# A change to a kernel

A Trainium2 kernel in Tile for eight cores. Each change is traced through the code before it is run; then its result is given, and at the end why.

## The inputs

From the reference program:

~~~python
kernel_name = 'mk_seq_postln_d1_jaxref_r4_c0cd9e'
~~~

The reference program's inputs, by name, type and shape, before any split over the cores:

~~~text
L0_attn_x: bfloat16 [8, 512, 256]
L0_attn_w_qkv: bfloat16 [768, 256]
L0_attn_w_proj: bfloat16 [256, 256]
L0_attn_q_norm_w: bfloat16 [16]
L0_attn_k_norm_w: bfloat16 [16]
L0_ffn_norm_weight: bfloat16 [256]
L0_ffn_router_w: bfloat16 [8, 256]
L0_ffn_sw1: bfloat16 [256, 1024]
L0_ffn_sb1: bfloat16 [1024]
L0_ffn_sw2: bfloat16 [1024, 256]
L0_ffn_sb2: bfloat16 [256]
L0_ffn_ew1: bfloat16 [8, 256, 1024]
L0_ffn_eb1: bfloat16 [8, 1024]
L0_ffn_ew2: bfloat16 [8, 1024, 256]
L0_ffn_eb2: bfloat16 [8, 256]
~~~

## The kernel

This version passes the check below.

~~~python
import ml_dtypes
import numpy as np
from concourse import mybir, bass
from concourse.libnrt import PhysicalAddress, get_dma_mask_from_physical, logical_to_physical_core_id
BF = mybir.dt.bfloat16
F32 = mybir.dt.float32
U32 = mybir.dt.uint32
ACT = mybir.ActivationFunctionType
ALU = mybir.AluOpType
AX = mybir.AxisListType
T = 512
D = 256
NH = 16
HD = 16
H = 1024
E = 8
NT = 4
C = 96
NC = E * C // 128
def input_shard_spec():
    return {"L0_attn_x": (("core_a", "core_b", "hbm"), None, None)}
def _consts():
    eye = np.eye(128)
    perm = np.zeros((128, 128))
    for f in range(128):
        i = f % 16
        if i < 8:
            perm[f + 8, f] = 1.0
        else:
            perm[f - 8, f] = 1.0
    p = np.arange(128)
    bones = (p[:, None] // 16 == p[None, :] // 16).astype(np.float64)
    upper = np.triu(np.ones((128, 128)), k=1)
    ones = np.ones((128, 128))
    sel = np.zeros((128, 256))
    for f in range(128):
        sel[f % 16, f] = 1.0
        sel[(f + 8) % 16, 128 + f] = 1.0
    iota = np.broadcast_to(np.arange(1, C + 1), (128, C))
    cb = np.concatenate([eye, perm, bones, upper, ones, sel, iota], axis=1)
    freqs = 32.0 ** (-np.arange(0, HD, 2, dtype=np.float64) / HD)
    ang = freqs[(p % 16) % 8][:, None] * np.arange(T)[None, :]
    cs = np.concatenate([np.cos(ang), np.sin(ang) * np.where(p % 16 < 8, -1.0, 1.0)[:, None]], axis=1)
    small = np.zeros((128, 16))
    small[:, 0] = 1e-6
    small[:, 1] = 1e-5
    small[:, 2] = 1e-13
    small[:, 3] = np.where((p // 16) % 2 == 0, 0.0, -30000.0)
    small[:, 4] = np.where((p // 16) % 2 == 1, 0.0, -30000.0)
    small[:, 8:16] = np.arange(8)[None, :]
    cf = np.concatenate([small, eye], axis=1)
    bf = ml_dtypes.bfloat16
    return cb.astype(bf), cs.astype(bf), np.ascontiguousarray(cf.astype(np.float32))
def kernel(tc, ins, outs):
    nc = tc.nc
    cb, cs, cf = _consts()
    cb_d = nc.inline_tensor(cb, name="const_b")
    cs_d = nc.inline_tensor(cs, name="const_cs")
    cf_d = nc.inline_tensor(cf, name="const_f")
    with tc.sbuf_pool(name="cst", bufs=1) as cst, tc.sbuf_pool(name="wk", bufs=2) as wk, tc.sbuf_pool(name="pp", bufs=4) as pp, tc.sbuf_pool(name="hp", bufs=6) as hp:
        body(nc, tc, ins, outs[0], (cb_d, cs_d, cf_d), cst, wk, pp, hp)
def drain(g):
    for _ in g:
        pass
def wait(n):
    for _ in range(n):
        yield
def body(nc, tc, ins, out, consts, cst, wk, pp, hp):
    pid = nc.sync.partition_id()
    nc.scalar.preload_act_table_set("natural_log_exp_and_others")
    cb = cst.tile([128, 896 + C], BF, name="cb")
    cs = cst.tile([128, 2, T], BF, name="cs")
    cf = cst.tile([128, 144], F32, name="cf")
    x_sb = cst.tile([128, NT, D], BF, name="x_sb")
    wqkv = cst.tile([128, 6, D], BF, name="wqkv")
    wproj = cst.tile([128, 2, D], BF, name="wproj")
    wcol = cst.tile([16, 2], BF, name="wcol")
    nwb = cst.tile([128, D], BF, name="nwb")
    nc.scalar.dma_start(out=wqkv[:], in_=ins["L0_attn_w_qkv"].rearrange("(n p) d -> p n d", p=128))
    nc.sync.dma_start(out=cb[:], in_=consts[0][:])
    nc.sync.dma_start(out=x_sb[:], in_=ins["L0_attn_x"][0].rearrange("(n p) d -> p n d", p=128))
    nc.sync.dma_start(out=cf[:], in_=consts[2][:])
    nc.sync.dma_start(out=wcol[:, 0:1], in_=ins["L0_attn_q_norm_w"][:].unsqueeze(1))
    nc.sync.dma_start(out=wcol[:, 1:2], in_=ins["L0_attn_k_norm_w"][:].unsqueeze(1))
    nc.sync.dma_start(out=cs[:].rearrange("p a t -> p (a t)"), in_=consts[1][:])
    nc.sync.dma_start(out=wproj[:], in_=ins["L0_attn_w_proj"].rearrange("(n p) d -> p n d", p=128))
    nc.sync.dma_start(out=nwb[:], in_=ins["L0_ffn_norm_weight"][:].unsqueeze(0).broadcast_to([128, D]))
    rw = cst.tile([E, D], BF, name="rw")
    nc.sync.dma_start(out=rw[:], in_=ins["L0_ffn_router_w"][:, :])
    bias1 = cst.tile([72, 128], BF, name="bias1")
    nc.sync.dma_start(out=bias1[0:64, :], in_=ins["L0_ffn_eb1"].rearrange("e (b p) -> (e b) p", p=128))
    nc.sync.dma_start(out=bias1[64:72, :], in_=ins["L0_ffn_sb1"].rearrange("(b p) -> b p", p=128))
    b2 = cst.tile([E + 1, D], BF, name="b2")
    nc.sync.dma_start(out=b2[0:E, :], in_=ins["L0_ffn_eb2"][:, :])
    nc.sync.dma_start(out=b2[E:E + 1, :], in_=ins["L0_ffn_sb2"][:].unsqueeze(0))
    w1 = []
    w2 = []
    for e in range(E + 1):
        w1.append(cst.tile([128, 2, H], BF, name=f"w1_{e}"))
        w2.append(cst.tile([128, 8, D], BF, name=f"w2_{e}"))
    for e in [E] + list(range(E)):
        s2 = ins["L0_ffn_sw2"] if e == E else ins["L0_ffn_ew2"][e]
        nc.sync.dma_start(out=w2[e][:], in_=s2.rearrange("(k p) h -> p k h", p=128))
    for e in [E] + list(range(E)):
        s1 = ins["L0_ffn_sw1"] if e == E else ins["L0_ffn_ew1"][e]
        nc.sync.dma_start(out=w1[e][:], in_=s1.rearrange("(k p) h -> p k h", p=128))
    ident = cb[:, 0:128]
    perm = cb[:, 128:256]
    bones = cb[:, 256:384]
    upper = cb[:, 384:512]
    ones = cb[:, 512:640]
    iotac = cb[:, 896:896 + C]
    iota8 = cf[:, 8:16]
    ident32 = cf[:, 16:144]
    eps_qk = cf[:, 0:1]
    eps_ln = cf[:, 1:2]
    eps2 = cf[:, 1:3]
    warm = cst.tile([128, 512], BF, name="warm")
    nc.vector.memset(warm[:], 1.0)
    vaug = cst.tile([128, NT, NH, 17], BF, name="vaug")
    nc.gpsimd.memset(vaug[:, :, :, 16:17], 1.0)
    comb = cst.tile([128, NT, E + 1], BF, name="comb")
    nc.gpsimd.memset(comb[:, :, E:E + 1], 1.0)
    xT = cst.tile([128, 2, T], BF, name="xT")
    wT = cst.tile([128, 2, 8, 128], BF, name="wT")
    wvT = cst.tile([128, 2, D], BF, name="wvT")
    wpT = cst.tile([128, 2, D], BF, name="wpT")
    qP = [cst.tile([128, 2, T], BF, name=f"qP{i}") for i in range(2)]
    kP = [cst.tile([128, 2, T], BF, name=f"kP{i}") for i in range(2)]
    rwT = cst.tile([128, 2, E], F32, name="rwT")
    b1T = cst.tile([128, 72], F32, name="b1T")
    nb1T = cst.tile([128, 72], F32, name="nb1T")
    bsel = cst.tile([128, E + 1, 8 * (E + 1) + 1], BF, name="bsel")
    nc.gpsimd.memset(bsel[:], 0.0)
    b2c = cst.tile([E + 1, D], BF, name="b2c")
    hT = cst.tile([128, 2, T], BF, name="hT")
    hn = cst.tile([128, NT, D], BF, name="hn")
    x1 = cst.tile([128, NT, D], F32, name="x1")
    rr1 = cst.tile([128, NT, 2], F32, name="rr1")
    mv = cst.tile([128, NT, 2], F32, name="mv")
    M = cst.tile([128, NT, E], BF, name="M")
    Dm = [cst.tile([128, E * C], BF, name=f"Dm{t}") for t in range(NT)]
    DT = [cst.tile([128, NC, 128], BF, name=f"DT{t}") for t in range(NT)]
    cT = cst.tile([E + 1, T], BF, name="cT")
    hS = cst.tile([128, 8, T], BF, name="hS")
    xg = [cst.tile([128, 2, E, C], BF, name=f"xg{i}") for i in range(2)]
    eo = [cst.tile([128, NC, D], BF, name=f"eo{i}") for i in range(2)]
    mine = [cst.tile([128, D], BF, name=f"mine{t}") for t in range(NT)]
    every = [cst.tile([128, 8, D], BF, name=f"every{t}") for t in range(NT)]
    with tc.psum_pool(name="psG", bufs=2) as psG, tc.psum_pool(name="psF", bufs=1) as psF:
        def gtile(shape, dt):
            return psG.tile(shape, dt, name="g")
        pools = {"f": psF, "e": psF}
        nf = [0]
        free_g = []
        def ftile(shape, dt=F32, fixed=False):
            nf[0] += not fixed
            if pools["f"] is psF or nf[0] % 4 == 0:
                return psF.tile(shape, dt, name="f")
            if nf[0] % 4 == 2 and free_g:
                return psG.tile(shape, dt, name="g")
            return pools["f"].tile(shape, dt, name="f")
        def etile(shape, dt=F32):
            return pools["e"].tile(shape, dt, name="f" if pools["e"] is psF else "e")
        po_now = []
        in_attn = []
        def dummy(n=1):
            for _ in range(n):
                nc.tensor.matmul(po_now[0][:, 272:512], lhsT=ident, rhs=warm[:, 0:240], start=True, stop=True)
        def front(psS):
            p = gtile([128, 512], F32)
            for i in range(8):
                nc.tensor.matmul(p[:], lhsT=warm[:, 0:128], rhs=warm[:], start=True, stop=True)
            ws = psS.tile([128, 2, 8, 128], BF, name="s")
            order = (0, 2, 1, 3)
            for half in range(2):
                for k in range(2):
                    for c in range(2):
                        n = order[2 * half + c]
                        src = wqkv[:, n, k * 128:(k + 1) * 128]
                        nc.tensor.transpose(ws[:, k, 4 * half + 2 * c, :], src, ident)
                        nc.tensor.matmul(ws[:, k, 4 * half + 2 * c + 1, :], lhsT=src, rhs=perm, is_transpose=True, start=True, stop=True)
                if half == 0:
                    nc.vector.tensor_copy(wT[:, :, 0:4, :], ws[:, :, 0:4, :])
                    for k in range(2):
                        p = ftile([128, T], BF)
                        for t in range(NT):
                            nc.tensor.transpose(p[:, t * 128:(t + 1) * 128], x_sb[:, t, k * 128:(k + 1) * 128], ident)
                        (nc.vector.tensor_copy if k else nc.scalar.copy)(xT[:, k, :], p[:])
                else:
                    nc.scalar.copy(wT[:, :, 4:8, :], ws[:, :, 4:8, :])
            p = gtile([128, 2, 2], F32)
            nc.tensor.matmul(p[:, 0, :], lhsT=cb[0:16, 640:768], rhs=wcol[:], start=True, stop=True)
            nc.tensor.matmul(p[:, 1, :], lhsT=cb[0:16, 768:896], rhs=wcol[:], start=True, stop=True)
            wf = cst.tile([128, 2, 2], F32, name="wf")
            nc.vector.tensor_copy(wf[:], p[:])
            dst = [(qP, 0, 0), (kP, 0, 1), (qP, 1, 0), (kP, 1, 1)]
            def vpart():
                p = gtile([128, 2, D], BF)
                for k in range(2):
                    for n in range(2):
                        nc.tensor.transpose(p[:, k, n * 128:(n + 1) * 128], wqkv[:, 4 + n, k * 128:(k + 1) * 128], ident)
                nc.vector.tensor_copy(wvT[:], p[:])
            def project(c):
                s = psS.tile([128, 2, 512], F32, name="s")
                for r in range(2):
                    for k in range(2):
                        nc.tensor.matmul(s[:, r, :], lhsT=wT[:, k, 2 * c + r, :], rhs=xT[:, k, :], start=(k == 0), stop=(k == 1))
                sq = wk.tile([128, 512], BF, name="sq")
                nc.scalar.activation(sq[:], s[:, 0, :], ACT.Square)
                return s, sq
            def values(t):
                pv = gtile([128, D], F32)
                for k in range(2):
                    nc.tensor.matmul(pv[:], lhsT=xT[:, k, t * 128:(t + 1) * 128], rhs=wvT[:, k, :], start=(k == 0), stop=(k == 1))
                nc.vector.tensor_copy(vaug[:, t, :, 0:16], pv[:].rearrange("p (h d) -> p h d", d=HD))
            def rotate(c, s, sq):
                outp, oc, wi = dst[c]
                pss = ftile([128, 512])
                nc.tensor.matmul(pss[:], lhsT=bones, rhs=sq[:], start=True, stop=True)
                ln = wk.tile([128, 512], F32, name="ln", bufs=1)
                nc.scalar.activation(ln[:], pss[:], ACT.Ln, bias=eps_qk, scale=1.0 / HD)
                rs = wk.tile([128, 2, 512], BF, name="rs")
                for par in range(2):
                    nc.scalar.activation(rs[:, par, :], ln[:], ACT.Exp, bias=cf[:, 3 + par:4 + par], scale=-0.5)
                t1 = wk.tile([128, 512], BF, name="t1")
                t2 = wk.tile([128, 512], BF, name="t2", bufs=1)
                nc.vector.scalar_tensor_tensor(t1[:], s[:, 0, :], wf[:, 0, wi:wi + 1], cs[:, 0, :], ALU.mult, ALU.mult)
                nc.vector.scalar_tensor_tensor(t2[:], s[:, 1, :], wf[:, 1, wi:wi + 1], cs[:, 1, :], ALU.mult, ALU.mult)
                nc.vector.tensor_tensor(t1[:], t1[:], t2[:], ALU.add)
                for par in range(2):
                    nc.vector.tensor_tensor(outp[par][:, oc, :], t1[:], rs[:, par, :], ALU.mult)
            pr = [project(0)]
            vpart()
            for c in range(4):
                if c < 3:
                    pr.append(project(c + 1))
                dummy(4)
                rotate(c, *pr[c])
                dummy(4)
                values(c)
                dummy(12 if c == 3 else 2)
        def small_weights():
            p = gtile([128, 2, D], BF)
            for k in range(2):
                for n in range(2):
                    nc.tensor.transpose(p[:, k, n * 128:(n + 1) * 128], wproj[:, n, k * 128:(k + 1) * 128], ident)
            nc.vector.tensor_copy(wpT[:], p[:])
            p = gtile([128, 2 * E + 72], BF)
            for k in range(2):
                nc.tensor.transpose(p[:, k * E:(k + 1) * E], rw[:, k * 128:(k + 1) * 128], ident[0:E, 0:E])
            nc.tensor.transpose(p[:, 2 * E:2 * E + 72], bias1[:], ident[0:72, 0:72])
            nc.vector.tensor_copy(b1T[:], p[:, 2 * E:2 * E + 72])
            nc.vector.tensor_scalar(nb1T[:], p[:, 2 * E:2 * E + 72], -1.0, None, ALU.mult)
            nc.vector.tensor_copy(bsel[:, :, 0:8 * (E + 1):E + 1], p[:, 2 * E:2 * E + 72].rearrange("p (e b) -> p e b", b=8))
            nc.vector.tensor_scalar(rwT[:].rearrange("p k e -> p (k e)"), p[:, 0:2 * E], -1.0, None, ALU.mult)
        ats = {}
        po_of = {}
        def steps_of(qt):
            nb = qt + 1
            if nb == 1:
                return [[[8 * c + 2 * j + par for c in range(2) for par in range(2)] for j in (j0, j0 + 2)] for j0 in range(2)]
            if nb == 2:
                return [[[8 * c + 2 * j + par for par in range(2)] for j in (j0, j0 + 2)] for c in range(2) for j0 in range(2)]
            return [[[8 * c + 2 * j + par] for j in (j0, j0 + 2)] for c in range(2) for j0 in range(2) for par in range(2)]
        def scores(qt, heads):
            qs = slice(qt * 128, (qt + 1) * 128)
            nb = qt + 1
            npk = len(heads[0])
            s = psS.tile([128, 2, 512], F32, name="s")
            P = pp.tile([128, 2, 4, 128], BF, name="P")
            for gi in range(npk):
                for kb in range(nb):
                    for bank in range(2):
                        i, c = heads[bank][gi] % 8, heads[bank][gi] // 8
                        j, par = i // 2, i % 2
                        b = gi * nb + kb
                        nc.tensor.matmul(s[:, bank, b * 128:(b + 1) * 128], lhsT=kP[par][32 * j:32 * j + 32, c, kb * 128:(kb + 1) * 128],
                                         rhs=qP[par][32 * j:32 * j + 32, c, qs], start=True, stop=True)
            w = npk * nb
            nc.scalar.activation(P[:, :, 0:w, :], s[:, :, 0:w * 128].rearrange("p a (b q) -> p a b q", q=128), ACT.Exp, scale=0.25)
            blk = P[:, :, qt:w:nb, :] if npk > 1 else P[:, :, qt, :]
            nc.gpsimd.affine_select(blk, blk, pattern=[[0, 2], [0, npk], [1, 128]] if npk > 1 else [[0, 2], [1, 128]], compare_op=ALU.is_ge, fill=0.0, base=0, channel_multiplier=-1)
            return P
        def pv(qt, heads, P, last):
            nb = qt + 1
            if qt not in po_of:
                po_of[qt] = po_now[0] = psO.tile([128, 512], F32, name="po")
            po = po_of[qt][:, 0:272].rearrange("p (h d) -> p h d", d=17)
            for bank in range(2):
                for gi, h in enumerate(heads[bank]):
                    for kb in range(nb):
                        nc.tensor.matmul(po[:, h, :], lhsT=P[:, bank, gi * nb + kb, :], rhs=vaug[:, kb, h, :], start=(kb == 0), stop=(kb == nb - 1))
            if last:
                with tc.high_priority():
                    rden = wk.tile([128, NH], F32, name="rden")
                    nc.vector.reciprocal(rden[:], po[:, :, 16])
                    at = wk.tile([128, NH, HD], BF, name="at")
                    nc.vector.tensor_tensor(at[:], po[:, :, 0:16], rden[:].unsqueeze(2).broadcast_to([128, NH, HD]), ALU.mult)
                ats[qt] = at
        def post(g, gaps):
            t0 = 2 * g
            tt = slice(t0, t0 + 2)
            ps = slice(g * 256, (g + 1) * 256)
            yield from wait(gaps[0])
            pt = gtile([128, 2, 2, 128], BF)
            for t in range(2):
                atf = ats[t0 + t][:].rearrange("p h d -> p (h d)")
                for k in range(2):
                    nc.tensor.transpose(pt[:, k, t, :], atf[:, k * 128:(k + 1) * 128], ident)
            aT = wk.tile([128, 2, 2, 128], BF, name="aT", bufs=1)
            (nc.scalar.copy if g else nc.vector.tensor_copy)(aT[:], pt[:])
            yield from wait(gaps[1])
            py = gtile([128, 2, D], F32)
            for t in range(2):
                for k in range(2):
                    nc.tensor.matmul(py[:, t, :], lhsT=aT[:, k, t, :], rhs=wpT[:, k, :], start=(k == 0), stop=(k == 1))
            y = x1[:, tt, :]
            nc.vector.tensor_tensor(y, py[:], x_sb[:, tt, :], ALU.add)
            st = wk.tile([128, 2, 6], F32, name="st")
            for t in range(2):
                nc.vector.bn_stats(st[:, t, :], y[:, t, :])
            for t in range(2):
                nc.vector.bn_aggr(mv[:, t0 + t, :], st[:, t, :])
            ve = wk.tile([128, 2, 2], F32, name="ve")
            nc.vector.tensor_tensor(ve[:], eps2.unsqueeze(1).broadcast_to([128, 2, 2]), mv[:, tt, 1:2].broadcast_to([128, 2, 2]), ALU.add)
            nc.scalar.activation(ve[:], ve[:], ACT.Ln)
            nc.scalar.activation(rr1[:, tt, :], ve[:], ACT.Exp, scale=-0.5)
            hf = wk.tile([128, 2, D], F32, name="hf", bufs=1)
            for t in range(2):
                nc.vector.scalar_tensor_tensor(hf[:, t, :], y[:, t, :], mv[:, t0 + t, 0:1], nwb[:], ALU.subtract, ALU.mult)
            yield from wait(gaps[2])
            pt = gtile([128, 2, 2, 128], F32)
            for t in range(2):
                for k in range(2):
                    nc.tensor.transpose(pt[:, k, t, :], hf[:, t, k * 128:(k + 1) * 128], ident32)
            h32 = wk.tile([128, 2, 2, 128], F32, name="h32", bufs=1)
            (nc.scalar.copy if g else nc.vector.tensor_copy)(h32[:], pt[:])
            for t in range(2):
                nc.vector.tensor_scalar(hn[:, t0 + t, :], hf[:, t, :], rr1[:, t0 + t, 1:2], None, ALU.mult)
            yield from wait(gaps[3])
            pl = gtile([128, 2, E], F32)
            for t in range(2):
                for k in range(2):
                    nc.tensor.matmul(pl[:, t, :], lhsT=h32[:, k, t, :], rhs=rwT[:, k, :], start=(k == 0), stop=(k == 1))
            pr = wk.tile([128, 2, E], F32, name="pr", bufs=1)
            for t in range(2):
                nc.scalar.activation(pr[:, t, :], pl[:, t, :], ACT.Exp, scale=rr1[:, t0 + t, 1:2])
            nc.vector.tensor_scalar(pr[:], pr[:], 1.0, None, ALU.add)
            nc.vector.reciprocal(pr[:], pr[:])
            m8 = wk.tile([128, 2, 8], F32, name="m8")
            i8 = wk.tile([128, 2, 8], U32, name="i8")
            for t in range(2):
                nc.vector.max(m8[:, t, :], pr[:, t, :])
            for t in range(2):
                nc.vector.max_index(i8[:, t, :], m8[:, t, :], pr[:, t, :])
            fi = wk.tile([128, 2, 2], F32, name="fi")
            nc.vector.tensor_copy(fi[:], i8[:, :, 0:2])
            oh = wk.tile([128, 2, 2, E], BF, name="oh", bufs=1)
            nc.vector.tensor_tensor(oh[:], iota8.unsqueeze(1).unsqueeze(1).broadcast_to([128, 2, 2, E]), fi[:].unsqueeze(3).broadcast_to([128, 2, 2, E]), ALU.is_equal)
            nc.vector.tensor_tensor(M[:, tt, :], oh[:, :, 0, :], oh[:, :, 1, :], ALU.add)
            pt = gtile([128, 2, 2, 128], BF)
            for t in range(2):
                for k in range(2):
                    nc.tensor.transpose(pt[:, k, t, :], hn[:, t0 + t, k * 128:(k + 1) * 128], ident)
            nc.scalar.copy(hT[:, :, ps], pt[:].rearrange("p k t q -> p k (t q)"))
            yield from wait(gaps[4])
            yield "routed"
            pc = gtile([128, 2, E], F32)
            nc.tensor.matmul(pc[:, 0, :], lhsT=upper, rhs=M[:, t0, :], start=True, stop=True)
            nc.tensor.matmul(pc[:, 1, :], lhsT=ones, rhs=M[:, t0, :], start=True, stop=False)
            nc.tensor.matmul(pc[:, 1, :], lhsT=upper, rhs=M[:, t0 + 1, :], start=False, stop=True)
            ps1 = wk.tile([128, 2, E], BF, name="ps1")
            nc.vector.scalar_tensor_tensor(ps1[:], pc[:], 1.0, M[:, tt, :], ALU.add, ALU.mult)
            for t in range(2):
                nc.vector.tensor_tensor(Dm[t0 + t][:].rearrange("p (e c) -> p e c", c=C), iotac.unsqueeze(1).broadcast_to([128, E, C]),
                                        ps1[:, t, :].unsqueeze(2).broadcast_to([128, E, C]), ALU.is_equal)
            sm = wk.tile([128, 2, 1], F32, name="sm")
            nc.vector.scalar_tensor_tensor(sm[:], m8[:, :, 0:1], 1e-6, m8[:, :, 1:2], ALU.add, ALU.add)
            nc.vector.reciprocal(sm[:], sm[:])
            nc.vector.tensor_tensor(pr[:], pr[:], sm[:].broadcast_to([128, 2, E]), ALU.mult)
            nc.vector.tensor_tensor(comb[:, tt, 0:E], M[:, tt, :], pr[:], ALU.mult)
        Dw = [cst.tile([128, E * C], BF, name=f"Dw{t}") for t in range(2)]
        def weigh(g):
            for t in range(2):
                nc.gpsimd.tensor_tensor(Dw[t][:].rearrange("p (e c) -> p e c", c=C), Dm[2 * g + t][:].rearrange("p (e c) -> p e c", c=C),
                                        comb[:, 2 * g + t, 0:E].unsqueeze(2).broadcast_to([128, E, C]), ALU.mult)
            for t in (2 * g, 2 * g + 1):
                nc.gpsimd.tensor_scalar(x1[:, t, :], x1[:, t, :], mv[:, t, 0:1], rr1[:, t, 0:1], ALU.subtract, ALU.mult)
        def slot_major(g):
            p = gtile([E + 1, 256], BF)
            for t in range(2):
                nc.tensor.transpose(p[:, t * 128:(t + 1) * 128], comb[:, 2 * g + t, :], ident)
            nc.scalar.copy(cT[:, g * 256:(g + 1) * 256], p[:])
            for t in range(2):
                pt = gtile([128, NC, 128], BF)
                for i in range(NC):
                    nc.tensor.transpose(pt[:, i, :], Dw[t][:, i * 128:(i + 1) * 128], ident)
                (nc.scalar.copy if t else nc.vector.tensor_copy)(DT[2 * g + t][:], pt[:])
                yield
        def relu_bias(o, p, b, n):
            with tc.high_priority():
                nc.vector.tensor_tensor(o, p, nb1T[:, b:b + n].unsqueeze(2).broadcast_to([128, n, p.shape[2]]), ALU.max)
        def relu(o, p, b, n):
            for i in range(n):
                with tc.high_priority():
                    nc.scalar.activation(o[:, i, :], p[:, i, :], ACT.Relu, bias=b1T[:, b + i:b + i + 1])
        HS, HE = 0, 3
        def correction():
            p = ftile([E + 1, D], fixed=True)
            flat = bsel[:].rearrange("p e x -> p (e x)")
            todo = [(e, hb) for e in [E] + list(range(E)) for hb in range(HS if e == E else HE, 8)]
            for i, (e, hb) in enumerate(todo):
                o = e * (8 * (E + 1)) + hb * (E + 1)
                nc.tensor.matmul(p[:], lhsT=flat[:, o:o + E + 1], rhs=w2[e][:, hb, :], start=(i == 0), stop=(i == len(todo) - 1))
                yield
            nc.vector.tensor_tensor(b2c[:], p[:], b2[:], ALU.add)
        def shared(g):
            ps = slice(g * 256, (g + 1) * 256)
            for h0 in range(0, 8, 2):
                p = ftile([128, 2, 256])
                for hb in (h0, h0 + 1):
                    for k in range(2):
                        nc.tensor.matmul(p[:, hb - h0, :], lhsT=w1[E][:, k, hb * 128:(hb + 1) * 128], rhs=hT[:, k, ps], start=(k == 0), stop=(k == 1))
                (relu_bias if h0 >= HS else relu)(hS[:, h0:h0 + 2, ps], p, 64 + h0, 2)
                yield
        def dispatch(g):
            for k in range(2):
                for o, n in ((0, 512), (512, 256)):
                    p = ftile([128, n])
                    for t in (2 * g, 2 * g + 1):
                        nc.tensor.matmul(p[:], lhsT=hn[:, t, k * 128:(k + 1) * 128], rhs=Dm[t][:, o:o + n], start=(t % 2 == 0), stop=(t % 2 == 1))
                    with tc.high_priority():
                        (nc.vector.tensor_copy if o else nc.scalar.copy)(xg[g][:, k].rearrange("p e c -> p (e c)")[:, o:o + n], p[:])
                    yield
        def experts(g):
            hid = []
            def fc2(q):
                sets = [((1, 32, 64, 0, 0), (2, 0, 64, 0, 64)), ((0, 0, 64, 1, 0), (3, 32, 64, 2, 64)),
                        ((0, 64, 32, 1, 64), (1, 0, 32, 1, 96), (2, 64, 32, 2, 0), (3, 0, 32, 2, 32))]
                pt = {}
                for si, pieces in enumerate(sets):
                    for hb in range(8):
                        for j, c0, n, ch, pp0 in pieces:
                            if ch not in pt:
                                pt[ch] = etile([128, D])
                            nc.tensor.matmul(pt[ch][pp0:pp0 + n, :], lhsT=hid[4 * q + j][:, hb, c0:c0 + n], rhs=w2[4 * q + j][:, hb, :], start=(hb == 0), stop=(hb == 7))
                    if si == 0:
                        with tc.high_priority():
                            nc.vector.tensor_copy(eo[g][:, 3 * q + 1, :], pt[0][:])
                    yield
                with tc.high_priority():
                    nc.scalar.copy(eo[g][:, 3 * q, :], pt[1][:])
                    nc.vector.tensor_copy(eo[g][:, 3 * q + 2, :], pt[2][:])
                yield
            for e in range(E):
                hid.append(hp.tile([128, 8, C], BF, name="hid"))
                for h0, h1 in ((0, HE), (HE, 8)):
                    p = ftile([128, h1 - h0, C])
                    for hb in range(h0, h1):
                        for k in range(2):
                            nc.tensor.matmul(p[:, hb - h0, :], lhsT=w1[e][:, k, hb * 128:(hb + 1) * 128], rhs=xg[g][:, k, e, :], start=(k == 0), stop=(k == 1))
                    (relu_bias if h0 else relu)(hid[e][:, h0:h1, :], p, e * 8 + h0, h1 - h0)
                    yield
                if e == 4:
                    yield from fc2(0)
            yield from fc2(1)
        def combine(g):
            for t in (2 * g, 2 * g + 1):
                qs = slice(t * 128, (t + 1) * 128)
                p = etile([128, D])
                for hb in range(8):
                    nc.tensor.matmul(p[:], lhsT=hS[:, hb, qs], rhs=w2[E][:, hb, :], start=(hb == 0), stop=False)
                nc.tensor.matmul(p[:], lhsT=cT[:, qs], rhs=b2c[:], start=False, stop=False)
                yield
                for i in range(NC):
                    nc.tensor.matmul(p[:], lhsT=DT[t][:, i, :], rhs=eo[g][:, i, :], start=False, stop=(i == NC - 1))
                y = wk.tile([128, D], F32, name="y2")
                nc.vector.tensor_tensor(y[:], p[:], x1[:, t, :], ALU.add)
                st = wk.tile([128, 6], F32, name="st2")
                nc.vector.bn_stats(st[:], y[:])
                m2 = wk.tile([128, 2], F32, name="m2")
                nc.vector.bn_aggr(m2[:], st[:])
                rr = wk.tile([128, 2], F32, name="rr2")
                nc.scalar.activation(rr[:, 0:1], m2[:, 1:2], ACT.Ln, bias=eps_ln)
                nc.scalar.activation(rr[:, 1:2], rr[:, 0:1], ACT.Exp, scale=-0.5)
                nc.vector.tensor_scalar(mine[t][:], y[:], m2[:, 0:1], rr[:, 1:2], ALU.subtract, ALU.mult)
                yield
        def ffn(g):
            yield from shared(g)
            yield from dispatch(g)
            for i, u in enumerate(experts(g)):
                if i == 4:
                    weigh(g)
                yield
            yield from slot_major(g)
            yield from combine(g)
        fa, fb = ffn(0), ffn(1)
        posts = [post(0, (1, 1, 3, 2, 3, 0, 4)), post(1, (2, 1, 7, 3, 6, 0, 8))]
        routed = set()
        live = []
        done = object()
        fill = correction()
        def slot(n_ffn):
            for g in list(live):
                r = next(posts[g], "done")
                if r == "routed":
                    routed.add(g)
                    if g == 0:
                        drain(fill)
                        dummy(6)
                elif r == "done":
                    live.remove(g)
            if 0 in routed:
                for _ in range(n_ffn):
                    next(fa, None)
                if in_attn:
                    dummy(2)
            else:
                for _ in range(3):
                    if next(fill, done) is done:
                        dummy()
        pe_order = tc.manual_schedule(engines={mybir.EngineType.PE, mybir.EngineType.Pool})
        pe_order.__enter__()
        with tc.psum_pool(name="psS", bufs=2) as psS, tc.psum_pool(name="psO", bufs=1) as psO:
            in_attn.append(True)
            po_now.append(psO.tile([128, 512], F32, name="po"))
            po_of[0] = po_now[0]
            front(psS)
            steps = [(qt, h) for qt in range(NT) for h in steps_of(qt)]
            pend = []
            def flush():
                qt, h, P = pend.pop(0)
                last = h == steps_of(qt)[-1]
                pv(qt, h, P, last)
                if last and qt % 2:
                    live.append(qt // 2)
            for n, (qt, h) in enumerate(steps):
                pend.append((qt, h, scores(qt, h)))
                if n == 1:
                    small_weights()
                if len(pend) > 2:
                    flush()
                if n > 1:
                    slot(1)
                else:
                    dummy(5)
            while pend:
                flush()
                slot(1)
        with tc.psum_pool(name="psF2", bufs=2) as psF2, tc.psum_pool(name="psE", bufs=3) as psE:
            pools["f"], pools["e"] = psF2, psE
            in_attn.clear()
            while live:
                slot(1)
            drain(fa)
            free_g.append(True)
            drain(fb)
            pe_order.__exit__(None, None, None)
            with tc.collective(replica_groups=[list(range(8))], shared_outs=[v[:] for v in every], sems=NT) as cc:
                for arm in tc.SwitchCoreId([mybir.EngineType.Pool], n=256):
                    node = arm.node_id_4
                    r = arm.logical % 8
                    base = arm.logical - r
                    phys = [logical_to_physical_core_id(base + i, node, trn_type="TRN2") for i in range(8)]
                    root = PhysicalAddress.from_phys(phys[0], node_id=node)
                    for t in range(NT):
                        cc.remote_dma(every[t][:, r, :], mine[t][:], remote_sem=cc.sems[t], pid=root.pnc, routing_id=root.rid,
                                      dma_engine_mask=get_dma_mask_from_physical(phys[r], phys[0]))
                    if r == 0:
                        tot = sum(bin(get_dma_mask_from_physical(q, phys[0])).count("1") for q in phys)
                        for t in range(NT):
                            cc.wait_inc(cc.sems[t], tot, acquire=[every[t][:]])
            for t in range(NT):
                with tc.If(pid < 1):
                    nc.sync.dma_start(out=out[:, t * 128:(t + 1) * 128, :].rearrange("r p d -> p r d"), in_=every[t][:])
~~~

## The check

Each version is built for the chip and then run in the instruction-level simulator with its race detector on. The run must end, and the outputs must be finite and agree with the reference within bounds. A version can fail by a data race, a semaphore race, a deadlock, NaN or inf, wrong values, a read of memory that it has not written, or a refusal by the build. The simulator fills memory that was never written with NaN and refuses most reads of bytes that still belong to an earlier tile. Tile gives a tile its slot at its first write; tiles of one tag take their slots in the order in which the code first writes them, while other ready work may be reordered; a deadlock over slots is found when the kernel is built. The race detector takes semaphore waits and drains, with what follows from them, as order. Queue order serves between TensorE's matmuls and transposes, except in the row-tile case below; on another engine it does not order a compute instruction's write after an earlier compute instruction's read, whatever the distance. It also counts as data races, when nothing orders them, two engines on one PSUM bank and 32-partition quadrant, reads included; two matmuls from different row tiles of one tiling mode into one bank and quadrant; and two Pool instructions in which different Q7 cores both read or both write the same 16 partitions, the cores being counted from each operand's start partition. A wait on an engine's compute instruction covers its earlier compute instructions. Most reads of SBUF or PSUM bytes last written under another tensor's name are refused, padding included.

## Change 1, to the kernel above

~~~diff
--- before.py
+++ after.py
@@ -163,10 +163,15 @@
         def etile(shape, dt=F32):
             return pools["e"].tile(shape, dt, name="f" if pools["e"] is psF else "e")
         po_now = []
+        done = object()
         in_attn = []
         def dummy(n=1):
             for _ in range(n):
                 nc.tensor.matmul(po_now[0][:, 272:512], lhsT=ident, rhs=warm[:, 0:240], start=True, stop=True)
+        def filler(n, corr=True):
+            for _ in range(n):
+                if not corr or next(fill, done) is done:
+                    dummy()
         def front(psS):
             p = gtile([128, 512], F32)
             for i in range(8):
@@ -235,25 +240,28 @@
             for c in range(4):
                 if c < 3:
                     pr.append(project(c + 1))
-                dummy(4)
+                if c == 1:
+                    bias_weights()
+                filler(4, False)
                 rotate(c, *pr[c])
-                dummy(4)
+                filler(4, False)
                 values(c)
-                dummy(12 if c == 3 else 2)
-        def small_weights():
+                filler(12 if c == 3 else 2, False)
+        def bias_weights():
+            p = gtile([128, 2 * E + 72], BF)
+            for k in range(2):
+                nc.tensor.transpose(p[:, k * E:(k + 1) * E], rw[:, k * 128:(k + 1) * 128], ident[0:E, 0:E])
+            nc.tensor.transpose(p[:, 2 * E:2 * E + 72], bias1[:], ident[0:72, 0:72])
+            nc.vector.tensor_copy(b1T[:], p[:, 2 * E:2 * E + 72])
+            nc.vector.tensor_scalar(rwT[:].rearrange("p k e -> p (k e)"), p[:, 0:2 * E], -1.0, None, ALU.mult)
+            nc.gpsimd.tensor_copy(bsel[:, :, 0:8 * (E + 1):E + 1], b1T[:].rearrange("p (e b) -> p e b", b=8))
+            nc.gpsimd.tensor_scalar(nb1T[:], b1T[:], -1.0, None, ALU.mult)
+        def proj_weights():
             p = gtile([128, 2, D], BF)
             for k in range(2):
                 for n in range(2):
                     nc.tensor.transpose(p[:, k, n * 128:(n + 1) * 128], wproj[:, n, k * 128:(k + 1) * 128], ident)
             nc.vector.tensor_copy(wpT[:], p[:])
-            p = gtile([128, 2 * E + 72], BF)
-            for k in range(2):
-                nc.tensor.transpose(p[:, k * E:(k + 1) * E], rw[:, k * 128:(k + 1) * 128], ident[0:E, 0:E])
-            nc.tensor.transpose(p[:, 2 * E:2 * E + 72], bias1[:], ident[0:72, 0:72])
-            nc.vector.tensor_copy(b1T[:], p[:, 2 * E:2 * E + 72])
-            nc.vector.tensor_scalar(nb1T[:], p[:, 2 * E:2 * E + 72], -1.0, None, ALU.mult)
-            nc.vector.tensor_copy(bsel[:, :, 0:8 * (E + 1):E + 1], p[:, 2 * E:2 * E + 72].rearrange("p (e b) -> p e b", b=8))
-            nc.vector.tensor_scalar(rwT[:].rearrange("p k e -> p (k e)"), p[:, 0:2 * E], -1.0, None, ALU.mult)
         ats = {}
         po_of = {}
         def steps_of(qt):
@@ -438,21 +446,18 @@
             def fc2(q):
                 sets = [((1, 32, 64, 0, 0), (2, 0, 64, 0, 64)), ((0, 0, 64, 1, 0), (3, 32, 64, 2, 64)),
                         ((0, 64, 32, 1, 64), (1, 0, 32, 1, 96), (2, 64, 32, 2, 0), (3, 0, 32, 2, 32))]
-                pt = {}
                 for si, pieces in enumerate(sets):
+                    if si < 2:
+                        p = etile([128, 1 + si, D])
                     for hb in range(8):
                         for j, c0, n, ch, pp0 in pieces:
-                            if ch not in pt:
-                                pt[ch] = etile([128, D])
-                            nc.tensor.matmul(pt[ch][pp0:pp0 + n, :], lhsT=hid[4 * q + j][:, hb, c0:c0 + n], rhs=w2[4 * q + j][:, hb, :], start=(hb == 0), stop=(hb == 7))
-                    if si == 0:
-                        with tc.high_priority():
-                            nc.vector.tensor_copy(eo[g][:, 3 * q + 1, :], pt[0][:])
+                            nc.tensor.matmul(p[pp0:pp0 + n, ch // 2, :], lhsT=hid[4 * q + j][:, hb, c0:c0 + n], rhs=w2[4 * q + j][:, hb, :], start=(hb == 0), stop=(hb == 7))
+                    with tc.high_priority():
+                        if si == 0:
+                            nc.vector.tensor_copy(eo[g][:, 3 * q + 1, :], p[:, 0, :])
+                        elif si == 2:
+                            nc.scalar.copy(eo[g][:, 3 * q:3 * q + 3:2, :], p[:])
                     yield
-                with tc.high_priority():
-                    nc.scalar.copy(eo[g][:, 3 * q, :], pt[1][:])
-                    nc.vector.tensor_copy(eo[g][:, 3 * q + 2, :], pt[2][:])
-                yield
             for e in range(E):
                 hid.append(hp.tile([128, 8, C], BF, name="hid"))
                 for h0, h1 in ((0, HE), (HE, 8)):
@@ -499,8 +504,6 @@
         posts = [post(0, (1, 1, 3, 2, 3, 0, 4)), post(1, (2, 1, 7, 3, 6, 0, 8))]
         routed = set()
         live = []
-        done = object()
-        fill = correction()
         def slot(n_ffn):
             for g in list(live):
                 r = next(posts[g], "done")
@@ -514,14 +517,11 @@
             if 0 in routed:
                 for _ in range(n_ffn):
                     next(fa, None)
-                if in_attn:
-                    dummy(2)
             else:
-                for _ in range(3):
-                    if next(fill, done) is done:
-                        dummy()
+                filler(2)
         pe_order = tc.manual_schedule(engines={mybir.EngineType.PE, mybir.EngineType.Pool})
         pe_order.__enter__()
+        fill = correction()
         with tc.psum_pool(name="psS", bufs=2) as psS, tc.psum_pool(name="psO", bufs=1) as psO:
             in_attn.append(True)
             po_now.append(psO.tile([128, 512], F32, name="po"))
@@ -538,17 +538,17 @@
             for n, (qt, h) in enumerate(steps):
                 pend.append((qt, h, scores(qt, h)))
                 if n == 1:
-                    small_weights()
+                    proj_weights()
                 if len(pend) > 2:
                     flush()
                 if n > 1:
                     slot(1)
                 else:
-                    dummy(5)
+                    dummy(4)
             while pend:
                 flush()
                 slot(1)
-        with tc.psum_pool(name="psF2", bufs=2) as psF2, tc.psum_pool(name="psE", bufs=3) as psE:
+        with tc.psum_pool(name="psF2", bufs=3) as psF2, tc.psum_pool(name="psE", bufs=2) as psE:
             pools["f"], pools["e"] = psF2, psE
             in_attn.clear()
             while live:
~~~

### Trace

1. Hunks in order.
 - (a) `done` moves up. New `filler(n, corr)` issues one `fill` step or one `dummy`.
 - (b) `front` calls `bias_weights()` at c == 1 and uses `filler(k, False)`. `small_weights` is split: `bias_weights` (psG tag g; b1T, rwT, and bsel and nb1T now on Pool) and `proj_weights`.
 - (c) `fc2` uses two tiles `[128, 1 + si, D]` (si = 0 and 1) instead of three, a single ACT copy to `eo[g][:, 3q:3q+3:2, :]`, and one fewer yield.
 - (d) `fill = correction()` is created later. `slot` loses `dummy(2)`, and its filler count goes from 3 to 2.
 - (e) `proj_weights` runs at n == 1, with `dummy(4)` there.
 - (f) psF2 goes from 2 to 3 buffers, psE from 3 to 2.

2. Names. `filler` reads `fill`, a local of `body`, assigned before `front(psS)` runs. Inside `front` every call passes `False`, so `not corr` short-circuits and only dummies go out. `bias_weights` and `proj_weights` are defined before the call to `front`. `in_attn` is still appended to and cleared, merely no longer read. No name is unbound.

3. `bias_weights`: operands. `p` is `[128, 88]` BF, one bank. The transposes write columns 0:8, 8:16 and 16:88 as bf16, of even count and unit step, at byte offsets 0, 16 and 32. All pairs are aligned words, as the Trainium skill's page on PSUM requires for 2-byte transposes. VectorE reads `p` into b1T and rwT. The Pool instructions take `b1T` as input, not `p`. Does Pool touch PSUM anywhere? `bsel` and `nb1T` come from `cst`, which is SBUF, so no.

4. `bias_weights`: values. b1T is F32 holding bf16 values exactly, so the cast into bsel loses nothing. The `0:72:9` slice of the 73-wide axis gives 8 positions, and the shape `[128, 9, 8]` equals `b1T` viewed with b=8. nb1T is minus b1T, as before. Who wrote bsel's other elements? `nc.gpsimd.memset(bsel[:], 0.0)` is earlier in the code, overlaps in the same tile, and is therefore a dependency that Tile tracks. Both Pool instructions start at partition 0, so each Q7 core writes only its own 16 partitions. The copy and the negation read b1T after VectorE's write, a tracked cross-engine dependency.

5. `bias_weights`: slots. At c == 1 the code order is project(2), bias tile, rotate(1), values(1). Tag g has two slots. The tiles ahead of the bias tile are vpart's and values(0)'s, each released by one VectorE copy that needs only earlier PE work. values(1) then waits for values(0)'s slot, and values(2) for the bias tile, released by the two VectorE reads. Pool's bsel copy is not a reader of `p`, so a slow Pool cannot hold the slot. PE now waits earlier for the `rw` and `bias1` loads; those loads wait on no compute, so no cycle forms.

6. First uses of what moved. `correction` reads bsel from n = 2 onward, later than `bias_weights`. wpT is read in `post(0)`, whose first step is at n = 7, after n == 1. rwT, b1T and nb1T are read later still. All writers precede their readers in code order.

7. `fill` against psF, which has one slot of tag f. `front`'s last ftile (rotate(3)) is finished before the first `next(fill)` at n = 2. The todo list has 8 + 8·5 = 48 entries. Steps per qt are 2, 4, 8, 8, so n runs 0..21. The last qt1 step is n = 5, flushed at n = 7, which starts post 0. Its gaps 1+1+3+2+3 = 10 put "routed" on the 11th call, n = 17. Filler at n = 2..16 issues 15·2 = 30 matmuls; `drain(fill)` issues the other 18 and the b2c add. Only then does `fa` begin and ask for an ftile. The accumulation is never interrupted within its own bank, since dummies go to the po bank.

8. Could a dummy hit po after psO closes? `filler` runs only while 0 is not routed, and routing occurs at n = 17, inside psO. `dummy(6)` is in that same slot. Within psO a dummy's start clears bits over the po bank, but each `pv` group is finished when `pv` returns and bits alone are cleared, so the sums stay.

9. Does `fc2` ever run with `pools["e"]` equal to psF? `fa` advances at n = 17..21 and in two tail slots: seven steps, four of `shared` and three of `dispatch`. Experts start after the pool switch, so `fc2` uses psE only.

10. PSUM space: attention 2 + 1 + 4 + 1 = 8 banks, as before. Afterwards 2 + 1 + 3 + 2 = 8. A `[128, 2, 256]` F32 tile is 2048 bytes, exactly one bank.

11. `fc2` indices. si = 0: ch 0 gives index 0, rows 0:64 and 64:128. si = 1: ch 1 writes `p[0:64, 0]`, ch 2 writes `p[64:128, 1]`. si = 2 keeps the same `p`: `p[64:96, 0]`, `p[96:128, 0]`, `p[0:32, 1]`, `p[32:64, 1]`. Both halves are fully covered. The copy's slice is 0, 2 for q = 0 and 3, 5 for q = 1; half 0 holds ch 1 (formerly 3q), half 1 ch 2 (formerly 3q+2). All agree.

12. The two halves now share a bank: does a start erase an open sum? In si = 1 the two interleaved groups lie on quadrants {0,1} and {2,3}; in si = 2 the four groups take one quadrant each. The page's zero region is the bank times the written quadrants, so no open group loses bits. The hb = 0 matmul of si = 2 on quadrant 2 clears the bits of ch 2's finished half there; bits go, data remain, and no later matmul adds to that half. So the sums survive. Every operand spans 128 contraction rows, so no distinct row tiles meet in the bank.

13. Evacuation: ACT reads `p` after si = 2, with PE done on that bank under Tile's tracking, and no VectorE instruction reads this tile. The si = 0 tile is in another slot and read by VectorE alone. The source shape `[128, 2, 256]` matches the destination.

14. psE with two slots: p0 and p1 per q, then one tile per t in `combine`. Each waits at most for the tile two before it, released by copies or an add that depend only on work earlier in the code, for the add Pool's rewrite of `x1` in `weigh` included. `fa` is drained before `fb` begins, so no second user interleaves. Tag f with three slots only loosens waits. hid: tile e = 6 needs tile 0's slot, whose last reader is fc2(0), issued after e = 4.

15. `weigh` at i == 4 precedes the first `fc2` (ten yields come before it), so the lost yield shifts nothing that `weigh` depends on. For g = 1, Pool overwrites Dw after `slot_major(0)` has been issued.

16. Weighing: the riskiest new access is the shared bank of ch 1 and ch 2, closed by `pieces` whose concurrent row ranges occupy disjoint quadrants. Next is Pool's write of bsel, closed by its SBUF source b1T. No fault was found, so the forecast is a pass.

Verdict before the run: it passes the check (chance of passing: 91 in 100).

### Result

The version passed the check.

## Why change 1 passed

A near version deadlocked:

~~~text
concourse.bass_interp.DeadlockException: Deadlock detected!
Tile f_383 (needed by I-384, InstMatmult from kernel.py::225) is waiting for a slot of tag 'f' (without tag= or offset=, a tile's tag is its name) of pool 'psF' (bufs=1); all of that tag's slots are held by f_378.
If the tiles on a line above must be live at the same time, raise bufs= for their tag or give some of them another tag.
Core 0, ins I-386, InstActivation from kernel.py::227 deadlocked waiting for instruction I-384, InstMatmult from kernel.py::225 to complete in instruction I-386
[cut]
~~~

From that version to this one:

~~~diff
--- before.py
+++ after.py
@@ -243,7 +243,7 @@
                 if c == 1:
                     bias_weights()
-                filler(4, c > 1)
+                filler(4, False)
                 rotate(c, *pr[c])
-                filler(4, c > 1)
+                filler(4, False)
                 values(c)
                 filler(12 if c == 3 else 2, False)
~~~

The tightest place is tag `f` of `psF`, which has `bufs=1`. `correction` takes that slot at its first matmul and frees it only after the last of 48, through the add into `b2c`. `rotate` takes the same tag for `pss`. The changed `front` keeps the two apart: both `filler(4, False)` calls short-circuit on `not corr`, so the first `next(fill, done)` comes at n = 2, after `rotate(3)`. Between n = 2 and n = 17 no other code calls `ftile`, and `drain(fill)` finishes the sum before `fa` asks for one.

The near version had `filler(4, c > 1)`. At c = 2 its first call issues four correction matmuls and opens the slot; `rotate(2)` then needs it while 44 matmuls remain. PE runs in written order (`manual_schedule`), so `pss`'s matmul waits for a slot whose release lies behind it. The message says f_383, needed by I-384, waits while f_378 holds all slots; f_378 is likely `correction`'s tile, I-384 the `pss` matmul and I-386 the `Ln` activation behind it. The rule comes from the code and the message: with one slot, no second tile may be first written before the holder's last reader can be reached. No run shows other separations.

On a chip. No chip run of this version is shown, and a pass in the simulator leaves that open.

The trace in hindsight. The forecast was right. Step 7 decided it: `rotate(3)` ends its use of the slot before the first `next(fill)` at n = 2, and `drain(fill)` precedes `fa`. Recounted, 48 entries, 22 steps, routed at n = 17, and 30 plus 18 matmuls all hold, as do the seven `fa` steps, the eight banks and the quadrants of `fc2`. One clause of step 6 is inexact: Pool reads `b1T` already inside `bias_weights`, as step 4 says, not later than `post(0)`; its writer still comes first, so the conclusion holds. The pass settles, in the simulator, the doubts on the shared `fc2` bank, on two `psE` slots and on Pool writing `bsel`. No step rested on left-out lines.

To carry over. When a resumable accumulation is used as filler, find every tile of its tag that is first written between its first and last matmul; with one slot and a fixed PE order, any such first write by PE deadlocks the build.
